# Two-batch transformer stack with quantised and float attention, norms and MLPs

A Trainium2 kernel in raw Bass, and a series of changes to it. Each change is traced through the code, then its result is given.

The kernel runs a stack of attention and feed-forward layers for two batches: `A1` and `A2` use quantised operands, and `L1`, `SA`, `CA` and `L3` use float operands split into bfloat16 parts. Each engine has its own class of generators, one thread per batch, and `weave` interleaves the two threads on that engine by yielded times and by the locks "row passes" and "passes". TensorE writes the PSUM buffers `RB`, `TB`, `PV` and `MB`, VectorE and ScalarE read them, and SyncE moves the loads, the stacked parts and the result. `Signal` objects order the engines: `tick` counts an increment for a named event and `at` gives the count to wait for. The program is built twice, because the first build records counts in `book` that the second build needs for events emitted later.

## The inputs

The reference program's inputs, by name, type and shape:

~~~text
x: float32 [2, 512, 128]
ctx_1024: float32 [2, 77, 128]
L0_xattn_ln1_g: float32 [128]
L0_xattn_ln1_b: float32 [128]
L0_xattn_ln2_g: float32 [128]
L0_xattn_ln2_b: float32 [128]
L0_xattn_ln3_g: float32 [128]
L0_xattn_ln3_b: float32 [128]
L0_xattn_a1_wq: float32 [128, 128]
L0_xattn_a1_wk: float32 [128, 128]
L0_xattn_a1_wv: float32 [128, 128]
L0_xattn_a1_wo: float32 [128, 128]
L0_xattn_a1_bo: float32 [128]
L0_xattn_a2_wq: float32 [128, 128]
L0_xattn_a2_wk: float32 [128, 128]
L0_xattn_a2_wv: float32 [128, 128]
L0_xattn_a2_wo: float32 [128, 128]
L0_xattn_a2_bo: float32 [128]
L0_xattn_ff_w1: float32 [128, 1024]
L0_xattn_ff_b1: float32 [1024]
L0_xattn_ff_w2: float32 [512, 128]
L0_xattn_ff_b2: float32 [128]
L0_xattn_d_q1: float32 [1]
L0_xattn_d_k1: float32 [1]
L0_xattn_d_v1: float32 [1]
L0_xattn_d_w1: float32 [1]
L0_xattn_d_q2: float32 [1]
L0_xattn_d_k2: float32 [1]
L0_xattn_d_v2: float32 [1]
L0_xattn_d_w2: float32 [1]
L1_xattn_Wq: float32 [128, 128]
L1_xattn_bq: float32 [128]
L1_xattn_Wk: float32 [128, 128]
L1_xattn_bk: float32 [128]
L1_xattn_Wv: float32 [128, 128]
L1_xattn_bv: float32 [128]
L1_xattn_Wo: float32 [128, 128]
L1_xattn_ln_gamma: float32 [128]
L1_xattn_ln_beta: float32 [128]
L2_xattn_sa_wq: float32 [128, 128]
L2_xattn_sa_wk: float32 [128, 128]
L2_xattn_sa_wv: float32 [128, 128]
L2_xattn_sa_wo: float32 [128, 128]
L2_xattn_ca_wq: float32 [128, 128]
L2_xattn_ca_wk: float32 [128, 128]
L2_xattn_ca_wv: float32 [128, 128]
L2_xattn_ca_wo: float32 [128, 128]
L2_xattn_ff_w1: float32 [512, 128]
L2_xattn_ff_b1: float32 [512]
L2_xattn_ff_w2: float32 [128, 512]
L2_xattn_ff_b2: float32 [128]
L2_xattn_ln1_g: float32 [128]
L2_xattn_ln1_b: float32 [128]
L2_xattn_ln2_g: float32 [128]
L2_xattn_ln2_b: float32 [128]
L2_xattn_ln3_g: float32 [128]
L2_xattn_ln3_b: float32 [128]
L3_xattn_Wq: float32 [128, 128]
L3_xattn_bq: float32 [128]
L3_xattn_Wk: float32 [128, 128]
L3_xattn_bk: float32 [128]
L3_xattn_Wv: float32 [128, 128]
L3_xattn_bv: float32 [128]
L3_xattn_gamma: float32 [128]
L3_xattn_beta: float32 [128]
~~~

## The kernel

This version passes the check below. Parts that the changes do not touch are left out, as marked.

~~~python
from contextlib import ExitStack
import concourse.bass as bass
from concourse import mybir
F32 = mybir.dt.float32
BF16 = mybir.dt.bfloat16
F16 = mybir.dt.float16
ALU = mybir.AluOpType
ACT = mybir.ActivationFunctionType
AX_X = mybir.AxisListType.X
P = 128
B = 2
SEQ = 512
CTX = 77
D = 128
QT = SEQ // P
NT = B * QT
H0, DH0 = 16, 8
FF0 = 512
FF2 = 512
PAD = 32
ROUND_HALF = 1024.0
MAGIC = 1.5 * 2.0 ** 23
Q_PARTS = (0, 0, 0, 1, 1, 2)
K_PARTS = (0, 1, 2, 0, 1, 0)
WEIGHTS = ["L0_a1_wq", "L0_a1_wk", "L0_a1_wv", "L0_a1_wo", "L0_a2_wq", "L0_a2_wk", "L0_a2_wv", "L0_a2_wo",
# ... lines 26 to 28 left out
COLS = ["L0_ln1_g", "L0_ln1_b", "L0_ln2_g", "L0_ln2_b", "L0_ln3_g", "L0_ln3_b",
        "L1_bq", "L1_bk", "L3_bq", "L3_bk"]
ROWS = ["L0_a1_bo", "L0_a2_bo", "L0_ff_b2", "L1_bv", "L1_ln_gamma", "L1_ln_beta",
        "L2_ln1_g", "L2_ln1_b", "L2_ln2_g", "L2_ln2_b", "L2_ln3_g", "L2_ln3_b", "L2_ff_b2",
        "L3_bv", "L3_gamma", "L3_beta"]
DELTAS = ["d_q1", "d_k1", "d_v1", "d_w1", "d_q2", "d_k2", "d_v2", "d_w2"]
class Signal:
    def __init__(self, sem, book, name):
        self.sem, self.book, self.name, self.count = sem, book, name, 0
    def tick(self, event, by=1):
        self.count += by
        self.book[(self.name, event)] = self.count
        return self.sem, by
    def at(self, event):
        return self.sem, self.book[self.name, event] if self.book.get("full") else 1
    def last(self):
        return self.sem, self.count
class Layer:
    def __init__(self, name, w, heads, self_attention, causal, scale, q_bias=None, k_bias=None, v_bias=None,
                 out=True):
        self.name, self.w, self.H, self.dh = name, w, heads, D // heads
        self.self_attention, self.causal, self.scale = self_attention, causal, scale
# ... lines 51 to 57 left out
        self.tiles = [(g, k, j) for g in range(self.groups) for k in range(self.key_tiles) for j in range(4)]
A1 = Layer("a1", ("L0_a1_wq", "L0_a1_wk", "L0_a1_wv", "L0_a1_wo"), 16, True, False, 8 ** -0.5)
A2 = Layer("a2", ("L0_a2_wq", "L0_a2_wk", "L0_a2_wv", "L0_a2_wo"), 16, False, False, 8 ** -0.5)
L1 = Layer("l1", ("L1_Wq", "L1_Wk", "L1_Wv", "L1_Wo"), 16, False, False, 8 ** -0.5, "L1_bq", "L1_bk", "L1_bv")
SA = Layer("sa", ("L2_sa_wq", "L2_sa_wk", "L2_sa_wv", "L2_sa_wo"), 16, True, True, 128 ** -0.5)
CA = Layer("ca", ("L2_ca_wq", "L2_ca_wk", "L2_ca_wv", "L2_ca_wo"), 16, False, False, 128 ** -0.5)
L3 = Layer("l3", ("L3_Wq", "L3_Wk", "L3_Wv", None), 8, False, True, 16 ** -0.5, "L3_bq", "L3_bk", "L3_bv",
           out=False)
FLOAT_LAYERS = [L1, SA, CA, L3]
QUANT_LAYERS = [A1, A2]
DEBUG = False
def first_of(layers, L, b, steps):
    n = 0
    for M in layers:
        if M is L:
            return n + b * len(steps(M))
        n += B * len(steps(M))
def unit_base(L, b):
    return first_of(QUANT_LAYERS, L, b, lambda M: M.units)
def tile_base(L, b):
    return first_of(FLOAT_LAYERS, L, b, lambda M: M.tiles)
TAKE, GIVE = "take", "give"
def weave(threads):
    clock = [0.0] * len(threads)
    live = set(range(len(threads)))
    waiting, holder = {}, {}
    while live:
        i = min((t for t in live if t not in waiting), key=lambda t: (clock[t], t))
        step = next(threads[i], None)
        if step is None:
            live.discard(i)
        elif isinstance(step, tuple):
            what, lock = step
            if what == GIVE:
                del holder[lock]
                for t in [t for t in waiting if waiting[t] == lock]:
                    del waiting[t]
                    holder[lock] = t
                    clock[t] = max(clock[t], clock[i])
            elif lock in holder:
                waiting[i] = lock
            else:
                holder[lock] = i
        else:
            clock[i] += step
def build(nc, book, x, ctx_t, weights, ff1, ff2, ff2b, cols, bias_cols, rows, deltas, ident_c, selector_c,
          masks_c, head_mask_c, out):
    with ExitStack() as ctx:
        def sb(name, shape, dt=F32):
            return ctx.enter_context(nc.sbuf_tensor(name, shape, dt))
        def psum(name, shape, dt=F32):
            return ctx.enter_context(nc.psum_tensor(name, shape, dt))
        def signal(name):
            return Signal(ctx.enter_context(nc.semaphore(name)), book, name)
        W = sb("W", [P, len(WEIGHTS), D])
# ... lines 113 to 116 left out
        C = sb("C", [P, len(COLS)])
        BC = sb("BC", [P, 2 * FF0 // P + FF2 // P])
        R_ = sb("Rrows", [P, len(ROWS), D])
        DL = sb("DL", [P, len(DELTAS)])
        IDF = sb("IDF", [P, P])
        IDB = sb("IDB", [P, P], BF16)
        IDH = sb("IDH", [P, P], F16)
        SEL = sb("SEL", [P, H0, P], BF16)
        MASK = sb("MASK", [P, 2, P], BF16)
        HM = sb("HM", [P, H0])
        QS_ = sb("QSc", [P, 2, 8])
        HALF = sb("HALF", [P, 8])
        X = sb("X", [P, NT, D])
        N = sb("N", [P, NT, D])
        HT = sb("HT", [P, B, SEQ])
        CT = sb("CT", [P, B * CTX])
        ST = sb("ST", [P, NT, 6])
        MV = sb("MV", [P, NT, 2])
        VE = sb("VE", [P, NT])
        RS = sb("RS", [P, NT])
        QI = sb("QI", [P, B, SEQ], BF16)
        KI = sb("KI", [P, B, SEQ], BF16)
        BIG = sb("BIG", [P, B, H0, SEQ], BF16)
        BIG2 = sb("BIG2", [P, B, H0, SEQ], BF16)
        KBD = BIG
        KBC = sb("KBC", [P, B, H0, CTX], BF16)
        VI = sb("VI", [P, B, QT, D], BF16)
        VC = sb("VC", [P, B, D], BF16)
        NR = 3
        MX = sb("MX", [P, NR, 8])
        NM0 = sb("NM0", [P, NR, 8])
        Z = sb("Z", [P, NR, 8])
        RZ = sb("RZ", [P, NR, 8])
        RW = sb("RW", [P, NR, 8])
        EB = sb("EB", [P, 8, SEQ])
        E = EB[:, 0:2 * NR, :].rearrange("p (r i) c -> p r i c", i=2)
        PQ = sb("PQ", [P, NR, 2, SEQ], F16)
        PT = sb("PT", [P, 2, 2 * SEQ], BF16)
        OT = sb("OT", [P, B, SEQ])
        X32 = sb("X32", [P, 2, SEQ])
        REM = sb("REM", [P, 2, SEQ])
        T1, T2 = X32[:, 0, :], X32[:, 1, :]
        PARTS = sb("PARTS", [P, 2, 3, SEQ], BF16)
        KS = BIG2
        QS = BIG
        V1 = sb("V1", [P, B, QT, H0, PAD])
        NM = sb("NM", [P, NT, H0])
        NMR = sb("NMR", [P, NT, H0])
        SP = sb("SP", [P, NT, P], BF16)
        MT = sb("MT", [P, B, SEQ], BF16)
        OP = sb("OP", [P, B, 4, SEQ])
        RD = sb("RD", [P, NT, H0])
        GE = EB[:, 6:8, :]
        AG = OP
        RB = [psum(f"RB{i}", [P, 2, SEQ]) for i in range(2)]
        TB = [psum(f"TB{i}", [P, SEQ]) for i in range(2)]
        PV = psum("PVb", [P, SEQ])
        MB = psum("MBb", [P, SEQ])
        parts_dram = {(w, L.name, b): nc.dram_tensor(f"{w}_parts_{L.name}_{b}", [3, P, SEQ], BF16).ap()
# ... lines 176 to 227 left out
        def col(name):
            i = COLS.index(name)
            return C[:, i:i + 1]
        def row(name, tiles):
            i = ROWS.index(name)
            return R_[:, i:i + 1, :].to_broadcast([P, tiles, D])
        def weight(name):
            return W[:, WEIGHTS.index(name), :]
        def tiles_of(b):
            return slice(b * QT, (b + 1) * QT)
        T_STATS, T_ROOT, T_SCALE, T_TAKE, T_PROJECT, T_SPREAD, T_ADD = 2.0, 1.3, 1.0, 1.5, 2.5, 4.0, 2.5
        T_QUANT_UNIT = {A1.name: 1.8, A2.name: 3.3}
        T_SPLIT, T_STACK, T_CHUNK, T_MLP_OUT, T_SHIFT, T_RETURN = 3.0, 7.0, 3.0, 4.0, 1.0, 1.2
        T_MAX_UNIT = {L1.name: 0.8, SA.name: 1.1, CA.name: 0.8, L3.name: 0.8}
        T_TILE = {L1.name: 0.6, SA.name: 0.45, CA.name: 0.6, L3.name: 0.6}
# ... lines 243 to 273 left out
        class Sync:
            def start(b):
                if b == 0:
                    def load(dst, src, sig):
                        nc.sync.dma_start(dst, src).then_inc(*sig.tick("all", 16))
                    xv = x.rearrange("(t p) d -> p t d", p=P)
                    load(X[:, 0:QT, :], xv[:, 0:QT, :], loaded_x)
                    load(C[:, :], cols, loaded_x)
                    load(IDF[:, :], ident_c, loaded_x)
                    load(DL[:, :], deltas.partition_broadcast(P).rearrange("p a n -> p (a n)"), loaded_x)
                    load(X[:, QT:, :], xv[:, QT:, :], loaded_x)
                    load(W[:, 0:4, :], weights[:, 0:4, :], loaded_first)
                    load(HM[:, :], head_mask_c, loaded_first)
                    load(CT[:, :], ctx_t, loaded_first)
                    load(R_[:, :, :], rows.partition_broadcast(P).rearrange("p a n d -> p (a n) d"), loaded_first)
                    load(W[:, 4:, :], weights[:, 4:, :], loaded_rest)
                    load(W1[:, :], ff1[:, 0:2 * FF0], loaded_rest)
                    load(W3[:, :], ff1[:, 2 * FF0:], loaded_rest)
                    load(W2[:, :, :], ff2, loaded_rest)
                    load(W4[:, :, :], ff2b, loaded_rest)
                    load(BC[:, :], bias_cols, loaded_rest)
                    load(SEL[:, :, :], selector_c, loaded_rest)
                    load(MASK[:, :, :], masks_c, loaded_rest)
                yield 0.1
            def stack(L, w, b):
# ... lines 299 to 310 left out
                for block_no, part in enumerate(Q_PARTS if w == "q" else K_PARTS):
                    src = dram[part, :, 0:n].rearrange("(h d) c -> d h c", d=L.dh)
                    sp.dma_start(dst[block_no * L.dh:(block_no + 1) * L.dh, b, 0:L.H, 0:n], src).then_inc(
                        *stacked[w, b].tick(L.name, 16))
            def pre_norm(name, b):
                yield T_STATS
                yield T_ROOT
                yield T_SCALE
                yield T_TAKE
# ... lines 320 to 330 left out
            def output(L, b, bias):
                yield T_TAKE
                yield T_ADD
# ... lines 334 to 339 left out
            def keys_values(L, b):
                Sync.stack(L, "k", b)
                yield T_SPLIT
                yield T_PROJECT
            def queries(L, b, source):
                yield T_TAKE
                Sync.stack(L, "q", b)
                yield T_SPLIT
                if L.self_attention:
                    yield from Sync.keys_values(L, b)
                yield T_STACK
            def float_attention(L, b):
                if L is L1:
                    yield TAKE, "row passes"
                    yield GIVE, "row passes"
                for u in range(len(L.units)):
                    yield T_MAX_UNIT[L.name]
                yield T_SHIFT
                yield T_TAKE
                yield TAKE, "passes"
                for n in range(len(L.tiles) + 4):
                    yield T_TILE[L.name]
                yield GIVE, "passes"
                for pair in range(QT // 2):
                    yield T_RETURN
            def post_norm(name, b, gamma, beta, kind):
                yield T_STATS
                yield T_ROOT
                if name == L3.name:
                    out_v = out.rearrange("(t p) d -> p t d", p=P)
                    nc.sync.wait_ge(*residual_ready.at((name, b)))
                    nc.sync.dma_start(out_v[:, tiles_of(b), :], X[:, tiles_of(b), :]).then_inc(
                        *stored.tick("all", 16))
                yield T_SCALE
        @block.sync
        def _(sp):
            weave([whole_thread(b, Sync) for b in range(B)])
            sp.wait_ge(*stored.at("all"))
        class Tensor:
            mb_read = None
            rb_read = [None, None]
            tb_read = [None, None]
            pv_read = None
            def start(b):
                if b == 0:
                    nc.tensor.wait_ge(*loaded_x.at("all"))
                yield 0.1
            def transpose_rows(name, b, src):
                pe = nc.tensor
                if Tensor.mb_read:
                    pe.wait_ge(*Tensor.mb_read)
                for t in range(QT):
                    last = pe.transpose(MB[:, t * P:(t + 1) * P], src[:, b * QT + t, :], IDF[:, :])
                last.then_inc(*rows_transposed.tick((name, b)))
                Tensor.mb_read = rows_taken.at((name, b))
            def pre_norm(name, b):
# ... lines 396 to 400 left out
                yield T_TAKE
            def project(what, L, b, src, width, reader):
                pe = nc.tensor
                pe.wait_ge(*Tensor.mb_read)
                pe.matmul(MB[:, 0:width], weight(L.w["qk".index(what)]), src, start=True, stop=True).then_inc(
                    *projected.tick((what, L.name, b)))
                Tensor.mb_read = reader
            def project_values(L, b, reader):
                pe = nc.tensor
                pe.wait_ge(*Tensor.mb_read)
                if L.self_attention:
                    for t in range(QT):
# ... lines 413 to 419 left out
            def quantised_attention(L, n, b):
                pe = nc.tensor
                pe.wait_ge(*loaded_first.at("all"))
                if L is A2:
                    pe.wait_ge(*loaded_rest.at("all"))
                pe.wait_ge(*rows_taken.at(("ln1" if L is A1 else "ln2", b)))
                src = HT[:, b, :] if L.self_attention else CT[:, b * CTX:(b + 1) * CTX]
                Tensor.project("k", L, b, src, L.keys, quantised.at(("k", L.name, b)))
# ... lines 428 to 438 left out
                for u in range(count + 4):
                    if u < count:
                        t, heads = L.units[u]
                        slot = (base + u) % 2
                        if Tensor.rb_read[slot]:
                            pe.wait_ge(*Tensor.rb_read[slot])
                        q = QI[:, b, t * P:(t + 1) * P]
                        for i in range(2):
# ... lines 447 to 486 left out
                Tensor.pv_read = attention_rows.at((L.name, b))
                yield GIVE, "row passes"
                yield GIVE, "passes"
            def output(L, b, bias):
                pe = nc.tensor
                pe.wait_ge(*attention_rows.at((L.name, b)))
                Tensor.transpose_rows(L.name + "_o", b, N)
                yield T_TAKE
                pe.wait_ge(*rows_taken.at((L.name + "_o", b)))
                pe.wait_ge(*Tensor.mb_read)
                for t in range(QT):
                    last = pe.matmul(MB[:, t * P:(t + 1) * P], OT[:, b, t * P:(t + 1) * P], weight(L.w[3]),
                                     start=True, stop=True)
                last.then_inc(*output_projected.tick((L.name, b)))
                Tensor.mb_read = output_added.at((L.name, b))
                yield T_ADD
            def mlp(name, b, gated):
# ... lines 504 to 510 left out
                for c in range(4):
                    slot = c % 2
                    if Tensor.tb_read[slot]:
                        pe.wait_ge(*Tensor.tb_read[slot])
                    if gated:
                        pe.wait_ge(*Tensor.pv_read)
                        pe.matmul(PV[:, :], w1[:, (4 + c) * P:(5 + c) * P], HT[:, b, :], start=True, stop=True)
                        Tensor.pv_read = gelu_ready.at((name, b, c))
                    pe.matmul(TB[slot][:, :], w1[:, c * P:(c + 1) * P], HT[:, b, :], start=True,
                              stop=True).then_inc(*hidden_ready.tick((name, b, c)))
                    Tensor.tb_read[slot] = hidden_taken.at((name, b, c))
                    yield T_CHUNK
                yield GIVE, "passes"
                pe.wait_ge(*hidden_taken.at((name, b, 3)))
                pe.wait_ge(*Tensor.mb_read)
                for t in range(QT):
                    for c in range(4):
# ... lines 528 to 532 left out
            def keys_values(L, b):
                src = HT[:, b, :] if L.self_attention else CT[:, b * CTX:(b + 1) * CTX]
                Tensor.project("k", L, b, src, L.keys, split_begun.at(("k", L.name, b)))
                yield T_SPLIT
                Tensor.project_values(L, b, values_ready.at((L.name, b)))
                yield T_PROJECT
# ... lines 539 to 548 left out
            def score_tile(L, b, n):
# ... lines 550 to 554 left out
                slot = gn % 2
                pe.wait_ge(*Tensor.tb_read[slot])
                o = TB[slot][0:kn, lo:SEQ]
                pe.matmul(o, KS[:, b, h, k * P:k * P + kn], QS[:, b, h, lo:SEQ], start=True, stop=False)
# ... lines 559 to 563 left out
            def value_tile(L, b, n):
# ... lines 565 to 569 left out
                if j == 0 and k == 0:
                    pe.wait_ge(*Tensor.pv_read)
                    Tensor.pv_read = group_taken.at((L.name, b, g))
                pe.matmul(PV[PAD * j:PAD * (j + 1), lo:SEQ], V1[:, b, k, 4 * g + j, :], EB[:, gn % 8, lo:SEQ],
                          start=(k == 0), stop=(k == L.key_tiles - 1), skip_group_check=True).then_inc(
                    *values_added.tick(gn))
            def float_attention(L, b):
                pe = nc.tensor
                if L is L1:
                    yield TAKE, "row passes"
                    yield GIVE, "row passes"
                pe.wait_ge(*stacked["k", b].at(L.name))
                pe.wait_ge(*stacked["q", b].at(L.name))
                for u, (t, heads) in enumerate(L.units):
                    slot = u % 2
                    pe.wait_ge(*Tensor.rb_read[slot])
                    for m, h in enumerate(heads):
                        q = QS[:, b, h, t * P:(t + 1) * P]
                        if L.self_attention:
                            w = (t + 1) * P
                            pe.matmul(RB[slot][:, m, 0:w], q, KS[:, b, h, 0:w], start=True, stop=False)
                            last = pe.matmul(RB[slot][:, m, t * P:w], IDB[:, :], MASK[:, 0, :], start=False,
                                             stop=True)
                        else:
                            o = RB[slot][:, m // 4, (m % 4) * CTX:(m % 4 + 1) * CTX]
                            masked = L.causal and t == 0
                            last = pe.matmul(o, q, KS[:, b, h, 0:CTX], start=True, stop=not masked)
                            if masked:
                                last = pe.matmul(o, IDB[:, :], MASK[:, 0, 0:CTX], start=False, stop=True)
                    last.then_inc(*row_scores_ready.tick((L.name, b, u)))
                    Tensor.rb_read[slot] = row_maxima_ready.at((L.name, b, u))
                    yield T_MAX_UNIT[L.name]
                yield T_SHIFT
                pe.wait_ge(*shift_parts_ready.at((L.name, b)))
                pe.wait_ge(*Tensor.mb_read)
                mb = MB[:, :].bitcast(BF16)
                for t in range(QT):
                    last = pe.transpose(mb[:, t * P:(t + 1) * P], SP[:, b * QT + t, :], IDB[:, :])
                last.then_inc(*shift_transposed.tick((L.name, b)))
                Tensor.mb_read = shift_taken.at((L.name, b))
                yield T_TAKE
                yield TAKE, "passes"
                pe.wait_ge(*shift_taken.at((L.name, b)))
                pe.wait_ge(*values_ready.at((L.name, b)))
                for n in range(len(L.tiles) + 4):
                    if n < len(L.tiles):
                        Tensor.score_tile(L, b, n)
                    if n % 4 == 3 and n >= 7:
                        for m in range(n - 7, n - 3):
                            Tensor.value_tile(L, b, m)
                    yield T_TILE[L.name]
                yield GIVE, "passes"
                pe.wait_ge(*group_taken.at((L.name, b, L.groups - 1)))
                for pair in range(QT // 2):
                    pe.wait_ge(*Tensor.rb_read[pair])
                    for i in range(2):
                        t = 2 * pair + i
                        for g in range(L.groups):
                            last = pe.transpose(RB[pair][:, i, g * P:(g + 1) * P], OP[:, b, g, t * P:(t + 1) * P],
                                                IDF[:, :])
                    last.then_inc(*rows_returned.tick((L.name, b, pair)))
                    Tensor.rb_read[pair] = attention_rows.at((L.name, b, pair))
                    yield T_RETURN
            def post_norm(name, b, gamma, beta, kind):
                yield T_STATS
                yield T_ROOT
                yield T_SCALE
        @block.tensor
        def _(pe):
            weave([whole_thread(b, Tensor) for b in range(B)])
        class Vector:
            parts_left = {}
            def start(b):
                dve = nc.vector
                if b == 0:
                    dve.wait_ge(*loaded_x.at("all"))
                    for n in range(2):
                        d = DL[:, 4 * n:4 * n + 4]
                        s = QS_[:, n, :]
                        dve.reciprocal(s[:, 0:4], d)
                        dve.tensor_tensor(s[:, 6:7], d[:, 2:3], d[:, 3:4], ALU.mult)
                        dve.tensor_tensor(s[:, 4:5], d[:, 0:1], d[:, 1:2], ALU.mult).then_inc(*dve_link.tick(0))
                        dve.wait_ge(*dve_link.last())
                        dve.tensor_scalar(s[:, 4:5], s[:, 4:5], A1.scale, None, ALU.mult).then_inc(*dve_link.tick(0))
                        dve.wait_ge(*dve_link.last())
                        dve.tensor_scalar(s[:, 5:6], s[:, 4:5], -1.0, None, ALU.mult).then_inc(
                            *scalars_ready.tick(n))
                    dve.tensor_copy(IDB[:, :], IDF[:, :])
                    dve.tensor_copy(IDH[:, :], IDF[:, :])
                yield 0.1
# ... lines 660 to 682 left out
            def pre_norm(name, b):
# ... lines 684 to 686 left out
                nc.vector.wait_ge(*root_ready.at((name, b)))
                Vector.scale_rows(b).then_inc(*rows_normalised.tick((name, b)))
                yield T_SCALE
                yield T_TAKE
            def post_norm(name, b, gamma, beta, kind):
                dve, ts = nc.vector, tiles_of(b)
                if name == L3.name:
                    dve.tensor_tensor(X[:, ts, :], X[:, ts, :], N[:, ts, :], ALU.add).then_inc(*dve_link.tick(0))
                    dve.wait_ge(*dve_link.last())
                Vector.statistics(name, b, kind)
                yield T_STATS
                yield T_ROOT
                dve.wait_ge(*root_ready.at((name, b)))
                if kind == "std":
                    dve.tensor_scalar(VE[:, ts], RS[:, ts], 1e-6, None, ALU.add).then_inc(*dve_link.tick(0))
                    dve.wait_ge(*dve_link.last())
                    dve.reciprocal(RS[:, ts], VE[:, ts]).then_inc(*dve_link.tick(0))
                    dve.wait_ge(*dve_link.last())
                Vector.scale_rows(b).then_inc(*dve_link.tick(0))
                dve.wait_ge(*dve_link.last())
                dve.tensor_tensor(N[:, ts, :], N[:, ts, :], row(gamma, QT), ALU.mult).then_inc(*dve_link.tick(0))
                dve.wait_ge(*dve_link.last())
                dve.tensor_tensor(X[:, ts, :], N[:, ts, :], row(beta, QT), ALU.add).then_inc(
                    *residual_ready.tick((name, b)))
                dve.wait_ge(*residual_ready.last())
                yield T_SCALE
            def quantise(dst, src, recip, event):
                dve = nc.vector
                dve.wait_ge(*projected.at(event))
                k, n = src.shape[0], src.shape[-1]
                dve.tensor_scalar(T1[0:k, 0:n], src, recip[0:k], MAGIC, ALU.mult, ALU.add).then_inc(*dve_link.tick(0))
                dve.wait_ge(*dve_link.last())
                dve.tensor_scalar(T2[0:k, 0:n], T1[0:k, 0:n], MAGIC - 128.0, MAGIC + 127.0, ALU.max,
                                  ALU.min).then_inc(*dve_link.tick(0))
                dve.wait_ge(*dve_link.last())
                dve.tensor_scalar(dst, T2[0:k, 0:n], MAGIC, None, ALU.subtract).then_inc(*quantised.tick(event))
                dve.wait_ge(*quantised.last())
            def quantised_attention(L, n, b):
# ... lines 725 to 746 left out
                for u in range(count + 4):
                    if u < count:
# ... lines 749 to 754 left out
                        else:
                            ins = dve.tensor_reduce(MX[:, g % NR, 0:8].rearrange("p (i j) -> p i j", i=2),
                                                    RB[g % 2][:, :, 0:4 * CTX].rearrange("p i (j c) -> p i j c", j=4),
                                                    AX_X, ALU.max)
                        ins.then_inc(*maxima_ready.tick(g))
                    if 1 <= u <= count:
                        g = base + u - 1
# ... lines 762 to 775 left out
                dve.tensor_scalar(N[:, tiles_of(b), :], PV[:, :].rearrange("p (t d) -> p t d", t=QT), s[:, 6:7],
                                  None, ALU.mult).then_inc(*attention_rows.tick((L.name, b)))
                yield GIVE, "row passes"
                yield GIVE, "passes"
            def add(event, b, bias):
                dve, ts = nc.vector, tiles_of(b)
                mb = MB[:, :].rearrange("p (t d) -> p t d", t=QT)
                dve.tensor_tensor(X[:, ts, :], X[:, ts, :], mb, ALU.add).then_inc(*output_added.tick(event))
                dve.wait_ge(*output_added.last())
                if bias:
                    dve.tensor_tensor(X[:, ts, :], X[:, ts, :], row(bias, QT), ALU.add).then_inc(*dve_link.tick(0))
                    dve.wait_ge(*dve_link.last())
            def output(L, b, bias):
                yield T_TAKE
                nc.vector.wait_ge(*output_projected.at((L.name, b)))
                Vector.add((L.name, b), b, bias)
                yield T_ADD
            def mlp(name, b, gated):
                dve, ts = nc.vector, tiles_of(b)
                yield TAKE, "passes"
                for c in range(4):
# ... lines 797 to 801 left out
                    else:
                        o = 2 * FF0 // P + c
                        ins = dve.tensor_scalar(AG[:, b, c, :], TB[c % 2][:, :], BC[:, o:o + 1], 0.0, ALU.add,
                                                ALU.max)
                    ins.then_inc(*hidden_taken.tick((name, b, c)))
                    yield T_CHUNK
                yield GIVE, "passes"
                dve.wait_ge(*mlp_ready.at((name, b)))
                Vector.add((name, b), b, None if gated else "L2_ff_b2")
                if gated:
                    dve.tensor_tensor(X[:, ts, :], X[:, ts, :], row("L0_ff_b2", QT), ALU.add).then_inc(
                        *residual_ready.tick((name, b)))
                    dve.wait_ge(*residual_ready.last())
                yield T_MLP_OUT
            def split(L, w, b, bias):
# ... lines 817 to 819 left out
                if w in Vector.parts_left:
                    dve.wait_ge(*Vector.parts_left[w])
                x32, rem, parts = X32[:, i, 0:n], REM[:, i, 0:n], PARTS[:, i, :, 0:n]
                dve.tensor_scalar(x32, MB[:, 0:n], bias if bias is not None else 0.0, None, ALU.add).then_inc(
                    *split_begun.tick((w, L.name, b)))
                dve.wait_ge(*split_begun.last())
# ... lines 826 to 835 left out
            def keys_values(L, b):
                dve = nc.vector
                Vector.split(L, "k", b, col(L.k_bias) if L.k_bias else None)
                yield T_SPLIT
                dve.wait_ge(*projected.at(("v", L.name, b)))
                dve.wait_ge(*padding_set.at((L.name, b)))
                if L.self_attention:
                    ins = dve.tensor_copy(V1[:, b, :, :, 0:L.dh],
                                          MB[:, :].rearrange("p (t h d) -> p t h d", t=QT, h=L.H))
                else:
                    src = MB[0:CTX, 0:D].rearrange("p (h d) -> p h d", h=L.H)
                    dst = V1[0:CTX, b, 0, 0:L.H, 0:L.dh]
                    if L.v_bias:
                        bias = R_[0:CTX, ROWS.index(L.v_bias), :].rearrange("p (h d) -> p h d", h=L.H)
                        ins = dve.tensor_tensor(dst, src, bias, ALU.add)
                    else:
                        ins = dve.tensor_copy(dst, src)
                ins.then_inc(*values_ready.tick((L.name, b)))
                yield T_PROJECT
            def queries(L, b, source):
                yield T_TAKE
                Vector.split(L, "q", b, col(L.q_bias) if L.q_bias else None)
                yield T_SPLIT
                if L.self_attention:
                    yield from Vector.keys_values(L, b)
                yield T_STACK
            def float_attention(L, b):
                dve, ts = nc.vector, tiles_of(b)
                if L is L1:
                    yield TAKE, "row passes"
                    yield GIVE, "row passes"
                for u, (t, heads) in enumerate(L.units):
                    dve.wait_ge(*row_scores_ready.at((L.name, b, u)))
                    nm = NM[:, b * QT + t, heads[0]:heads[-1] + 1]
                    if L.self_attention:
                        ins = dve.tensor_reduce(nm, RB[u % 2][:, :, 0:(t + 1) * P], AX_X, ALU.max, negate=True)
                    else:
                        ins = dve.tensor_reduce(nm.rearrange("p (i j) -> p i j", i=2),
                                                RB[u % 2][:, :, 0:4 * CTX].rearrange("p i (j c) -> p i j c", j=4),
                                                AX_X, ALU.max, negate=True)
                    ins.then_inc(*row_maxima_ready.tick((L.name, b, u)))
                    yield T_MAX_UNIT[L.name]
                dve.wait_ge(*row_maxima_ready.last())
                nm, rem = NM[:, ts, 0:L.H], NMR[:, ts, 0:L.H]
                dve.tensor_copy(SP[:, ts, 0:L.H], nm).then_inc(*dve_link.tick(0))
                dve.wait_ge(*dve_link.last())
                dve.tensor_tensor(rem, nm, SP[:, ts, 0:L.H], ALU.subtract).then_inc(*dve_link.tick(0))
                dve.wait_ge(*dve_link.last())
                dve.tensor_copy(SP[:, ts, H0:H0 + L.H], rem).then_inc(*dve_link.tick(0))
                dve.wait_ge(*dve_link.last())
                dve.tensor_tensor(SP[:, ts, 2 * H0:2 * H0 + L.H], rem, SP[:, ts, H0:H0 + L.H],
                                  ALU.subtract).then_inc(*shift_parts_ready.tick((L.name, b)))
                yield T_SHIFT
                yield T_TAKE
                yield TAKE, "passes"
                for n in range(len(L.tiles) + 4):
                    yield T_TILE[L.name]
                yield GIVE, "passes"
                for pair in range(QT // 2):
                    dve.wait_ge(*rows_returned.at((L.name, b, pair)))
                    src = RB[pair][:, :, 0:L.H * PAD].rearrange("p i (h c) -> p i h c", c=PAD)
                    tp = slice(b * QT + 2 * pair, b * QT + 2 * pair + 2)
                    dve.reciprocal(RD[:, tp, 0:L.H].rearrange("p i (h o) -> p i h o", o=1),
                                   src[:, :, :, L.dh:L.dh + 1]).then_inc(*dve_link.tick(0))
                    dve.wait_ge(*dve_link.last())
                    for i in range(2):
                        t = b * QT + 2 * pair + i
                        ins = dve.tensor_tensor(N[:, t, :].rearrange("p (h d) -> p h d", h=L.H), src[:, i, :, 0:L.dh],
                                                RD[:, t, 0:L.H].rearrange("p (h o) -> p h o", o=1)
                                                .to_broadcast([P, L.H, L.dh]), ALU.mult)
                    ins.then_inc(*attention_rows.tick((L.name, b, pair)))
                    attention_rows.tick((L.name, b), 0)
                    yield T_RETURN
                dve.wait_ge(*attention_rows.last())
        @block.vector
        def _(dve):
            weave([whole_thread(b, Vector) for b in range(B)])
        class Scalar:
            def start(b):
                if b == 0:
                    nc.scalar.wait_ge(*loaded_x.at("all"))
                yield 0.1
            def take_rows(name, b, dst, gain=None, offset=None):
# ... lines 919 to 922 left out
                else:
                    ins = act.copy(dst, MB[:, :])
                ins.then_inc(*rows_taken.tick((name, b)))
            def pre_norm(name, b):
                yield T_STATS
# ... lines 928 to 931 left out
            def post_norm(name, b, gamma, beta, kind):
                yield T_STATS
                yield T_ROOT
                yield T_SCALE
            def quantised_attention(L, n, b):
# ... lines 937 to 946 left out
                for u in range(count + 4):
                    if u < count:
# ... lines 949 to 954 left out
                        for i in range(2 * per_bank):
                            bank, at = i // per_bank, (i % per_bank) * L.keys
                            ins = act.activation(E[:, r, bank, at:at + L.keys], RB[g % 2][:, bank, at:at + L.keys],
                                                 ACT.Exp, bias=NM0[:, r, i:i + 1], scale=QS_[:, n, 4:5],
                                                 accum_out=Z[:, r, i:i + 1])
                        ins.then_inc(*exp_ready.tick(g))
                    yield T_QUANT_UNIT[L.name]
                yield GIVE, "row passes"
                yield GIVE, "passes"
            def output(L, b, bias):
                Scalar.take_rows(L.name + "_o", b, OT[:, b, :])
                yield T_TAKE
                yield T_ADD
# ... lines 968 to 986 left out
            def keys_values(L, b):
                yield T_SPLIT
                yield T_PROJECT
# ... lines 990 to 996 left out
            def take_group(L, b, g):
                act = nc.scalar
                last_tile = (g + 1) * L.key_tiles * 4 - 1
                act.wait_ge(*values_added.at(tile_base(L, b) + last_tile))
                act.copy(OP[:, b, g, :], PV[:, :]).then_inc(*group_taken.tick((L.name, b, g)))
            def float_attention(L, b):
                act = nc.scalar
                if L is L1:
                    yield TAKE, "row passes"
                    yield GIVE, "row passes"
                for u in range(len(L.units)):
                    yield T_MAX_UNIT[L.name]
                yield T_SHIFT
                act.wait_ge(*shift_transposed.at((L.name, b)))
                act.copy(MT[:, b, :], MB[:, 0:SEQ // 2].bitcast(BF16)).then_inc(*shift_taken.tick((L.name, b)))
                yield T_TAKE
                yield TAKE, "passes"
                base = tile_base(L, b)
                if L is L1 and b == 0:
                    act.wait_ge(*probs_rounded.at(unit_base(A2, B - 1) + len(A2.units) - 1))
                    act.wait_ge(*hidden_taken.at(("ff0", B - 1, 3)))
                for n in range(len(L.tiles) + 4):
                    if n < len(L.tiles):
                        g, k, j = L.tiles[n]
                        gn = base + n
                        kn, lo = L.key_rows, k * P if L.causal and L.self_attention else 0
                        act.wait_ge(*shifted_scores_ready.at(gn))
                        if gn >= 8:
                            act.wait_ge(*values_added.at(gn - 8))
                        act.activation(EB[0:kn, gn % 8, lo:SEQ], TB[gn % 2][0:kn, lo:SEQ], ACT.Exp,
                                       scale=L.scale).then_inc(*tile_exp_ready.tick(gn))
                    m = n - 4
                    if m >= 0 and (m + 1) % (4 * L.key_tiles) == 0:
                        Scalar.take_group(L, b, m // (4 * L.key_tiles))
                    yield T_TILE[L.name]
                yield GIVE, "passes"
                for pair in range(QT // 2):
                    yield T_RETURN
        @block.scalar
        def _(act):
            weave([whole_thread(b, Scalar) for b in range(B)])
        class Pool:
            def start(b):
                pool = nc.gpsimd
                if b == 0:
                    pool.memset(HALF[:, 0:QT], -0.5)
                    pool.memset(HALF[:, QT:2 * QT], 0.5).then_inc(*constants_set.tick("powers"))
                    pool.wait_ge(*constants_set.last())
                yield 0.1
# ... lines 1046 to 1063 left out
            def post_norm(name, b, gamma, beta, kind):
                yield T_STATS
                Pool.root(name, b, 0.5 if kind == "std" else -0.5)
                yield T_ROOT
                yield T_SCALE
            def quantised_attention(L, n, b):
# ... lines 1070 to 1080 left out
                for u in range(count + 4):
# ... lines 1082 to 1088 left out
                    if 1 <= u <= count:
# ... lines 1090 to 1097 left out
                        for i in range(nh):
                            bank, at = i // per_bank, (i % per_bank) * L.keys
                            ins = pool.tensor_scalar(PQ[:, r, bank, at:at + L.keys], E[:, r, bank, at:at + L.keys],
                                                     RW[:, r, i:i + 1], ROUND_HALF, ALU.mult, ALU.add)
                        ins.then_inc(*probs_rounded.tick(g))
                    yield T_QUANT_UNIT[L.name]
                yield GIVE, "row passes"
# ... lines 1105 to 1108 left out
            def output(L, b, bias):
                yield T_TAKE
                yield T_ADD
# ... lines 1112 to 1117 left out
            def keys_values(L, b):
                pool = nc.gpsimd
                if L is not L1:
                    M = FLOAT_LAYERS[FLOAT_LAYERS.index(L) - 1]
                    pool.wait_ge(*values_added.at(tile_base(M, b) + len(M.tiles) - 1))
                    pool.memset(V1[:, b, 0, :, :], 0.0).then_inc(*padding_zeroed.tick((L.name, b)))
                    pool.wait_ge(*padding_zeroed.last())
                kt, kn = L.key_tiles, L.key_rows
                pool.memset(V1[0:kn, b, 0:kt, 0:L.H, L.dh:L.dh + 1], 1.0).then_inc(*padding_set.tick((L.name, b)))
                yield T_SPLIT
                yield T_PROJECT
            def queries(L, b, source):
                yield T_TAKE
                yield T_SPLIT
                if L.self_attention:
                    yield from Pool.keys_values(L, b)
                yield T_STACK
            def float_attention(L, b):
                if L is L1:
                    yield TAKE, "row passes"
                    yield GIVE, "row passes"
                for u in range(len(L.units)):
                    yield T_MAX_UNIT[L.name]
                yield T_SHIFT
                yield T_TAKE
                yield TAKE, "passes"
                for n in range(len(L.tiles) + 4):
                    yield T_TILE[L.name]
                yield GIVE, "passes"
                for pair in range(QT // 2):
                    yield T_RETURN
        @block.gpsimd
        def _(pool):
            weave([whole_thread(b, Pool) for b in range(B)])
def kernel(**inputs):
# ... lines 1153 to 1156 left out
    def arr(name):
        return np.asarray(inputs[name])
    def named(n):
        return arr(n.replace("L", "L", 1)[:2] + "_xattn" + n[2:])
# ... lines 1161 to 1181 left out
    given = {k: np.ascontiguousarray(a) for k, a in given.items()}
    book = {}
    for _ in range(2):
        nc = bacc.Bacc("TRN2", target_bir_lowering=False, num_devices=1)
        args = {k: nc.dram_tensor(f"in_{k}", a.shape, mybir.dt.from_np(a.dtype), kind="ExternalInput").ap()
                for k, a in given.items()}
        out = nc.dram_tensor("out", (B * SEQ, D), F32, kind="ExternalOutput").ap()
        build(nc, book, out=out, **args)
        book['full'] = True
    got = run(nc, [{f"in_{k}": a for k, a in given.items()}], core_ids=[0])
    return got.results[0]["out"].reshape(B, SEQ, D)
~~~

## The check

Each version is built for the chip and then run in the instruction-level simulator with its race detector on. The run must end, and the outputs must be finite and agree with the reference within bounds. A version can fail by a data race (a PSUM bank conflict among them), a semaphore race, a deadlock, NaN or inf, wrong values, a read of memory that it has not written, or a refusal by the build. The simulator fills memory that was never written with NaN and refuses most reads of bytes that still belong to an earlier tile.

## Change 1, to the kernel above

This one passes the check and is taken as given; a later change starts from it.

~~~diff
--- before.py
+++ after.py
@@ -40,7 +40,7 @@
         self.book[(self.name, event)] = self.count
         return self.sem, by
     def at(self, event):
-        return self.sem, self.book[self.name, event] if self.book.get("full") else 1
+        return self.sem, self.book.get((self.name, event), 1)
     def last(self):
         return self.sem, self.count
 class Layer:
@@ -1187,6 +1187,5 @@
                 for k, a in given.items()}
         out = nc.dram_tensor("out", (B * SEQ, D), F32, kind="ExternalOutput").ap()
         build(nc, book, out=out, **args)
-        book['full'] = True
     got = run(nc, [{f"in_{k}": a for k, a in given.items()}], core_ids=[0])
     return got.results[0]["out"].reshape(B, SEQ, D)
~~~

## Change 2, to the kernel above

This one passes the check and is taken as given; a later change starts from it.

~~~diff
--- before.py
+++ after.py
@@ -349,11 +349,10 @@
                     yield from Sync.keys_values(L, b)
                 yield T_STACK
             def float_attention(L, b):
-                if L is L1:
-                    yield TAKE, "row passes"
-                    yield GIVE, "row passes"
+                yield TAKE, "row passes"
                 for u in range(len(L.units)):
                     yield T_MAX_UNIT[L.name]
+                yield GIVE, "row passes"
                 yield T_SHIFT
                 yield T_TAKE
                 yield TAKE, "passes"
~~~

## Change 3, on top of change 1

~~~diff
--- before.py
+++ after.py
@@ -493,7 +493,6 @@
                 Tensor.transpose_rows(L.name + "_o", b, N)
                 yield T_TAKE
                 pe.wait_ge(*rows_taken.at((L.name + "_o", b)))
-                pe.wait_ge(*Tensor.mb_read)
                 for t in range(QT):
                     last = pe.matmul(MB[:, t * P:(t + 1) * P], OT[:, b, t * P:(t + 1) * P], weight(L.w[3]),
                                      start=True, stop=True)
@@ -1187,5 +1186,6 @@
                 for k, a in given.items()}
         out = nc.dram_tensor("out", (B * SEQ, D), F32, kind="ExternalOutput").ap()
         build(nc, book, out=out, **args)
+        book['full'] = True
     got = run(nc, [{f"in_{k}": a for k, a in given.items()}], core_ids=[0])
     return got.results[0]["out"].reshape(B, SEQ, D)
~~~

The change removes the wait on `Tensor.mb_read` before the projection matmuls in `Tensor.output` and sets `book['full']` again after each build. Two things are to be checked: whether the wait on `rows_taken` alone covers the last reader of `MB`, including work the other batch emits during `yield T_TAKE`, and whether `Signal.at` returns the recorded counts in the second build whether or not `full` is set.

`Tensor.mb_read` is shared by both batches. `transpose_rows` sets it to `rows_taken.at((name, b))`; `project` waits on it, writes `MB` and replaces it, for float keys with `split_begun.at(("k", L.name, b))`. After giving up "passes" in `L1`, batch 0 spends 2.4 on returns, 4.0 on output, 4.3 on the norm and 4.5 on `T_TAKE` and `T_SPLIT`, so its `SA` key projection comes at 15.2. Batch 1 holds the lock for 20 × 0.6 = 12.0, emits its `L1` output transposes at 14.4 and, after `yield T_TAKE`, its matmuls at 15.9.

TensorE's queue is thus: batch 1's transposes, batch 0's key projection, batch 1's output matmuls, all into `MB`. The matmuls' remaining wait on `rows_taken` was already met before the projection. Nothing holds them until VectorE's `dve.tensor_scalar(x32, MB[:, 0:n],` has read the keys. Write and read can meet in one bank, which the Trainium skill's page on PSUM says the hardware does not arbitrate.

`at` never reads `full`, so the counts are as recorded and the data race on `MB` remains.

Verdict: it fails with a data race.

Result: the version failed with a data race.

~~~text
PsumBankConflict: PSUM bank conflict (core 0): DVE READ(MBb) and the earlier PE WRITE(MBb) both use PSUM bank 7, partitions 0-31, and nothing orders them: the earlier instruction is PE instruction #1862 and engine DVE is only synchronized with PE instructions through #1858. Two engines may not access one 2048-byte PSUM bank within the same 32-partition quadrant at the same time, reads included and whether or not their bytes overlap (here partitions 0-127 on PE and 0-127 on DVE): the bank is one single-ported RAM per partition and the hardware does not arbitrate. On trn2 the NEFF runs to completion and NRT reports TRAINIUM_NC_ERROR_TYPE_PSUM_COLLISION (NRT_EXEC_COMPLETED_WITH_ERR, code 1004), a colliding read can return corrupted data and a colliding Activation or DVE write is mostly dropped; measured for every pairing of a PE write, an Activation read or write and a DVE read or write in one block, clean across quadrants and across banks. Order the two with a semaphore wait, or put them on different banks. (neuron-cc's scheduler fences such pairs, in a pass concourse does not run; Tile serializes the accesses to each PSUM bank.)
[cut]
~~~

## Change 4, to the kernel above

~~~diff
--- before.py
+++ after.py
@@ -493,7 +493,6 @@
                 Tensor.transpose_rows(L.name + "_o", b, N)
                 yield T_TAKE
                 pe.wait_ge(*rows_taken.at((L.name + "_o", b)))
-                pe.wait_ge(*Tensor.mb_read)
                 for t in range(QT):
                     last = pe.matmul(MB[:, t * P:(t + 1) * P], OT[:, b, t * P:(t + 1) * P], weight(L.w[3]),
                                      start=True, stop=True)
@@ -1187,6 +1186,5 @@
                 for k, a in given.items()}
         out = nc.dram_tensor("out", (B * SEQ, D), F32, kind="ExternalOutput").ap()
         build(nc, book, out=out, **args)
-        book['full'] = True
     got = run(nc, [{f"in_{k}": a for k, a in given.items()}], core_ids=[0])
     return got.results[0]["out"].reshape(B, SEQ, D)
~~~

The change removes the wait on `Tensor.mb_read` before the matmuls in `Tensor.output` and the line that sets `book['full']` after each build. Two things are to be checked: whether `Signal.at` gives each wait in the second build the count of its own event, and whether `rows_taken` alone covers the last reader of `MB` when the other batch emits work during `yield T_TAKE`.

`at` returns `self.book[self.name, event] if self.book.get("full") else 1`. With the assignment gone, `self.book.get("full")` is empty in the second build too, and every `at` there returns 1. `Sync.start` attaches `loaded_x.tick("all", 16)` to five loads, the two halves of `X` and `C`, `IDF` and `DL`, so the semaphore climbs to 5 × 16 = 80. `nc.scalar.wait_ge(*loaded_x.at("all"))` in `Scalar.start` should ask for 80 and asks for 1.

The first load's increments meet that wait, and so do those of the fifth; the wait identifies no event. The Trainium skill's page on DMA states that only the full count means all data has landed, so ScalarE can go on while four loads are still moving. This is a semaphore race on `loaded_x`.

The second place is faulty too: `project` of the other batch can write `MB` during `yield T_TAKE`, and only `Tensor.mb_read` names its reader. Those matmuls come after an attention layer, whereas the wait in `start` opens ScalarE's stream, so the semaphore is met first.

Verdict: it fails with a semaphore race.

Result: the version failed with a semaphore race.

~~~text
SemaphoreRace: Activation (I-6447) waits for semaphore $100 loaded_x >= 1, which can be met by SP (I-52) (incremented it to 16) and also by SP (I-56) (incremented it to 80): on hardware the wait may pass after either.
~~~

## Change 5, on top of change 2

~~~diff
--- before.py
+++ after.py
@@ -377,6 +377,7 @@
         class Tensor:
             mb_read = None
             rb_read = [None, None]
+            rb_turn = 0
             tb_read = [None, None]
             pv_read = None
             def start(b):
@@ -574,13 +575,11 @@
                     *values_added.tick(gn))
             def float_attention(L, b):
                 pe = nc.tensor
-                if L is L1:
-                    yield TAKE, "row passes"
-                    yield GIVE, "row passes"
+                yield TAKE, "row passes"
                 pe.wait_ge(*stacked["k", b].at(L.name))
                 pe.wait_ge(*stacked["q", b].at(L.name))
                 for u, (t, heads) in enumerate(L.units):
-                    slot = u % 2
+                    slot = Tensor.rb_turn = 1 - Tensor.rb_turn
                     pe.wait_ge(*Tensor.rb_read[slot])
                     for m, h in enumerate(heads):
                         q = QS[:, b, h, t * P:(t + 1) * P]
@@ -598,6 +597,7 @@
                     last.then_inc(*row_scores_ready.tick((L.name, b, u)))
                     Tensor.rb_read[slot] = row_maxima_ready.at((L.name, b, u))
                     yield T_MAX_UNIT[L.name]
+                yield GIVE, "row passes"
                 yield T_SHIFT
                 pe.wait_ge(*shift_parts_ready.at((L.name, b)))
                 pe.wait_ge(*Tensor.mb_read)
@@ -620,14 +620,15 @@
                 yield GIVE, "passes"
                 pe.wait_ge(*group_taken.at((L.name, b, L.groups - 1)))
                 for pair in range(QT // 2):
-                    pe.wait_ge(*Tensor.rb_read[pair])
+                    slot = Tensor.rb_turn = 1 - Tensor.rb_turn
+                    pe.wait_ge(*Tensor.rb_read[slot])
                     for i in range(2):
                         t = 2 * pair + i
                         for g in range(L.groups):
-                            last = pe.transpose(RB[pair][:, i, g * P:(g + 1) * P], OP[:, b, g, t * P:(t + 1) * P],
+                            last = pe.transpose(RB[slot][:, i, g * P:(g + 1) * P], OP[:, b, g, t * P:(t + 1) * P],
                                                 IDF[:, :])
                     last.then_inc(*rows_returned.tick((L.name, b, pair)))
-                    Tensor.rb_read[pair] = attention_rows.at((L.name, b, pair))
+                    Tensor.rb_read[slot] = attention_rows.at((L.name, b, pair))
                     yield T_RETURN
             def post_norm(name, b, gamma, beta, kind):
                 yield T_STATS
@@ -638,6 +639,7 @@
             weave([whole_thread(b, Tensor) for b in range(B)])
         class Vector:
             parts_left = {}
+            rb_turn = 0
             def start(b):
                 dve = nc.vector
                 if b == 0:
@@ -860,21 +862,21 @@
                 yield T_STACK
             def float_attention(L, b):
                 dve, ts = nc.vector, tiles_of(b)
-                if L is L1:
-                    yield TAKE, "row passes"
-                    yield GIVE, "row passes"
+                yield TAKE, "row passes"
                 for u, (t, heads) in enumerate(L.units):
                     dve.wait_ge(*row_scores_ready.at((L.name, b, u)))
                     nm = NM[:, b * QT + t, heads[0]:heads[-1] + 1]
+                    slot = Vector.rb_turn = 1 - Vector.rb_turn
                     if L.self_attention:
-                        ins = dve.tensor_reduce(nm, RB[u % 2][:, :, 0:(t + 1) * P], AX_X, ALU.max, negate=True)
+                        ins = dve.tensor_reduce(nm, RB[slot][:, :, 0:(t + 1) * P], AX_X, ALU.max, negate=True)
                     else:
                         ins = dve.tensor_reduce(nm.rearrange("p (i j) -> p i j", i=2),
-                                                RB[u % 2][:, :, 0:4 * CTX].rearrange("p i (j c) -> p i j c", j=4),
+                                                RB[slot][:, :, 0:4 * CTX].rearrange("p i (j c) -> p i j c", j=4),
                                                 AX_X, ALU.max, negate=True)
                     ins.then_inc(*row_maxima_ready.tick((L.name, b, u)))
                     yield T_MAX_UNIT[L.name]
-                dve.wait_ge(*row_maxima_ready.last())
+                yield GIVE, "row passes"
+                dve.wait_ge(*row_maxima_ready.at((L.name, b, len(L.units) - 1)))
                 nm, rem = NM[:, ts, 0:L.H], NMR[:, ts, 0:L.H]
                 dve.tensor_copy(SP[:, ts, 0:L.H], nm).then_inc(*dve_link.tick(0))
                 dve.wait_ge(*dve_link.last())
@@ -892,7 +894,8 @@
                 yield GIVE, "passes"
                 for pair in range(QT // 2):
                     dve.wait_ge(*rows_returned.at((L.name, b, pair)))
-                    src = RB[pair][:, :, 0:L.H * PAD].rearrange("p i (h c) -> p i h c", c=PAD)
+                    slot = Vector.rb_turn = 1 - Vector.rb_turn
+                    src = RB[slot][:, :, 0:L.H * PAD].rearrange("p i (h c) -> p i h c", c=PAD)
                     tp = slice(b * QT + 2 * pair, b * QT + 2 * pair + 2)
                     dve.reciprocal(RD[:, tp, 0:L.H].rearrange("p i (h o) -> p i h o", o=1),
                                    src[:, :, :, L.dh:L.dh + 1]).then_inc(*dve_link.tick(0))
@@ -1000,11 +1003,10 @@
                 act.copy(OP[:, b, g, :], PV[:, :]).then_inc(*group_taken.tick((L.name, b, g)))
             def float_attention(L, b):
                 act = nc.scalar
-                if L is L1:
-                    yield TAKE, "row passes"
-                    yield GIVE, "row passes"
+                yield TAKE, "row passes"
                 for u in range(len(L.units)):
                     yield T_MAX_UNIT[L.name]
+                yield GIVE, "row passes"
                 yield T_SHIFT
                 act.wait_ge(*shift_transposed.at((L.name, b)))
                 act.copy(MT[:, b, :], MB[:, 0:SEQ // 2].bitcast(BF16)).then_inc(*shift_taken.tick((L.name, b)))
@@ -1132,11 +1134,10 @@
                     yield from Pool.keys_values(L, b)
                 yield T_STACK
             def float_attention(L, b):
-                if L is L1:
-                    yield TAKE, "row passes"
-                    yield GIVE, "row passes"
+                yield TAKE, "row passes"
                 for u in range(len(L.units)):
                     yield T_MAX_UNIT[L.name]
+                yield GIVE, "row passes"
                 yield T_SHIFT
                 yield T_TAKE
                 yield TAKE, "passes"
~~~

The change holds "row passes" through the maxima units on the other four engines and picks `RB` slots in `float_attention` by an alternating `rb_turn` kept separately in `Tensor` and `Vector`. Two things are to be checked: whether both `rb_turn` counters flip in the same order across batches, units and pairs, and whether `Tensor.rb_read[slot]` always names that slot's last reader, `quantised_attention` included.

`Tensor` and `Vector` are emitted by separate `weave` calls that see only times and locks. In both, `float_attention` now yields a TAKE, one `T_MAX_UNIT` per unit, a GIVE, `T_SHIFT`, `T_TAKE`, the pass steps and two `T_RETURN`. Each flips `rb_turn` once before every `T_MAX_UNIT` and every `T_RETURN`, from 0, in a class made anew by `build`. Flip k therefore picks the same buffer on both engines, even where one batch's returns fall among the other's units. In `float_attention` only times are yielded while "row passes" is held, and it is given up before "passes" is asked for, so no holder there blocks.

Each write of `RB[slot]` waits on `Tensor.rb_read[slot]` and stores its own reader there: `row_maxima_ready`, ticked by the reduce on that buffer, or `attention_rows`, ticked by the pair's last multiply on VectorE's in-order queue. `quantised_attention` waits on the same list with `slot = (base + u) % 2`; entries belong to buffers, not turns, so a change of user still waits for that buffer. `row_maxima_ready.at((L.name, b, len(L.units) - 1))` names this batch's last unit whatever the other batch emits after the GIVE.

Verdict: it passes the check.

Result: the version passed the check.
